# A change to a kernel

A Trainium2 kernel in Tile for eight cores. Each change is traced through the code before it is run; then its result is given, and at the end why.

## The inputs

From the reference program:

~~~python
kernel_name = 'mk_macaron_d1_jaxref_r8_138754'
~~~

The reference program's inputs, by name, type and shape, before any split over the cores:

~~~text
L0_attn_x: bfloat16 [2, 1024, 128]
L0_attn_Wq: bfloat16 [128, 128]
L0_attn_bq: bfloat16 [128]
L0_attn_Wk: bfloat16 [128, 1024]
L0_attn_bk: bfloat16 [1024]
L0_attn_Wv: bfloat16 [128, 1024]
L0_attn_bv: bfloat16 [1024]
L0_attn_Wo: bfloat16 [1024, 128]
L0_attn_bo: bfloat16 [128]
L0_attn_Wc: bfloat16 [8, 64]
L0_ffn_group_centroids: bfloat16 [8, 128]
L0_ffn_expert_centroids: bfloat16 [32, 128]
L0_ffn_bias: bfloat16 [32]
L0_ffn_wg: bfloat16 [32, 128, 256]
L0_ffn_wu: bfloat16 [32, 128, 256]
L0_ffn_wd: bfloat16 [32, 256, 128]
L0_ffn_sg: bfloat16 [128, 256]
L0_ffn_su: bfloat16 [128, 256]
L0_ffn_sd: bfloat16 [256, 128]
~~~

## The kernel

This version passes the check below.

~~~python
import contextlib
import numpy as np
import concourse.bass as bass
from concourse import mybir
F32 = mybir.dt.float32
BF = mybir.dt.bfloat16
AF = mybir.ActivationFunctionType
OP = mybir.AluOpType
AX = mybir.AxisListType
R8 = ("core_a", "core_b", "hbm")
GROUPS = [list(range(8))]
E, G, H, D = 32, 8, 256, 128
CAP = 320
def input_shard_spec():
    return {
        "L0_attn_x": (None, R8, None),
        "L0_attn_Wq": (None, R8),
        "L0_attn_bq": (R8,),
        "L0_attn_Wk": (None, R8),
        "L0_attn_Wv": (None, R8),
    }
def kernel(tc, ins, outs):
    nc = tc.nc
    st = contextlib.ExitStack()
    with st:
        cst = st.enter_context(tc.sbuf_pool(name="cst", bufs=1))
        sb = st.enter_context(tc.sbuf_pool(name="sb", bufs=1))
        ps = st.enter_context(tc.psum_pool(name="ps", bufs=1))
        dram = st.enter_context(tc.tile_pool(name="dram", bufs=3, space=bass.MemoryType.DRAM))
        def psA(name, shape=(128, 1024), dt=F32):
            return ps.tile(list(shape), dt, name=name, tag="A", bufs=3)
        def psX(name, shape, dt=F32):
            return ps.tile(list(shape), dt, name=name, tag="X", bufs=2)
        x_bf = cst.tile([128, 2, D], BF, name="x_bf")
        nc.sync.dma_start(out=x_bf[:], in_=ins["L0_attn_x"].rearrange("b p d -> p b d"))
        sgu = cst.tile([128, 2, H], BF, name="sgu")
        wg = cst.tile([128, E, H], BF, name="wg")
        wu = cst.tile([128, E, H], BF, name="wu")
        wd = cst.tile([128, E, 2, D], BF, name="wd")
        sd = cst.tile([128, 2, D], BF, name="sd")
        cent_bf = cst.tile([G + E, D], BF, name="cent_bf")
        nc.scalar.dma_start(out=cent_bf[0:G, :], in_=ins["L0_ffn_group_centroids"][:, :])
        nc.scalar.dma_start(out=cent_bf[G:, :], in_=ins["L0_ffn_expert_centroids"][:, :])
        nc.sync.dma_start(out=sgu[:, 0, :], in_=ins["L0_ffn_sg"][:, :])
        nc.sync.dma_start(out=sgu[:, 1, :], in_=ins["L0_ffn_su"][:, :])
        bias_bf = cst.tile([128, E], BF, name="bias_bf")
        nc.scalar.dma_start(out=bias_bf[:], in_=ins["L0_ffn_bias"][:].unsqueeze(0).broadcast_to([128, E]))
        def wload(c0, c1):
            a = nc.sync.dma_start(out=wg[:, c0:c1, :], in_=ins["L0_ffn_wg"][c0:c1].rearrange("e d h -> d e h"))
            b = nc.sync.dma_start(out=wu[:, c0:c1, :], in_=ins["L0_ffn_wu"][c0:c1].rearrange("e d h -> d e h"))
            return [a, b]
        def wdload(c0, c1):
            return [nc.sync.dma_start(
                out=wd[:, c0:c1, :, :], in_=ins["L0_ffn_wd"][c0:c1].rearrange("e (p j) d -> p e j d", j=2))]
        wload(0, 2)
        wload(2, 4)
        nc.sync.dma_start(out=sd[:], in_=ins["L0_ffn_sd"].rearrange("(p j) d -> p j d", j=2))
        tab = np.zeros((8, 8, 128), np.float32)
        for r in range(8):
            tab[r, :r, :] = 1.0
        tabd = nc.inline_tensor(tab)
        rmask = cst.tile([8, 128], F32, name="rmask")
        pid = nc.scalar.partition_id()
        nc.scalar.dma_start(out=rmask[:], in_=tabd[bass.ds(pid, 1), :, :].rearrange("o k m -> (o k) m"))
        idf = cst.tile([128, 128], F32, name="idf")
        nc.gpsimd.memset(idf[:], 0.0)
        nc.gpsimd.affine_select(out=idf[:], in_=idf[:], compare_op=OP.not_equal, fill=1.0, base=0,
                                pattern=[[-1, 128]], channel_multiplier=1)
        cpow = cst.tile([128, 2], F32, name="cpow")
        nc.vector.memset(cpow[:], -0.5)
        ones_bf = cst.tile([128, 128], BF, name="ones_bf")
        nc.vector.memset(ones_bf[:], 1.0)
        ones8 = cst.tile([8, 128], F32, name="ones8")
        nc.vector.memset(ones8[:], 1.0)
        idb = cst.tile([128, 128], BF, name="idb")
        nc.gpsimd.tensor_copy(out=idb[:], in_=idf[:])
        tri = cst.tile([128, 128], BF, name="tri")
        x0 = sb.tile([128, 2, D], F32, name="x0")
        nc.vector.tensor_copy(out=x0[:], in_=x_bf[:])
        def ln_stats(xt, bs, nm):
            n = len(bs)
            s6 = sb.tile([128, n, 6], F32, name="s6" + nm)
            mv = sb.tile([128, n, 2], F32, name="mv" + nm)
            rstd = sb.tile([128, n], F32, name="rstd" + nm)
            ve = sb.tile([128, n], F32, name="ve" + nm)
            for k, b in enumerate(bs):
                nc.vector.bn_stats(out=s6[:, k, :], in_=xt[:, b, :])
            for k, b in enumerate(bs):
                nc.vector.bn_aggr(out=mv[:, k, :], in_=s6[:, k, :])
            nc.vector.tensor_scalar(out=ve[:], in0=mv[:, :, 1], scalar1=1e-5, scalar2=None, op0=OP.add)
            nc.gpsimd.tensor_tensor(out=rstd[:], in0=ve[:], in1=cpow[:, 0:n], op=OP.pow)
            return mv, rstd
        ch = cst.tile([128, G + E], BF, name="ch")
        cl = cst.tile([128, G + E], BF, name="cl")
        def centroids():
            cent = sb.tile([G + E, D], F32, name="cent")
            cn = sb.tile([G + E, D], F32, name="cn")
            css = sb.tile([G + E, 1], F32, name="css")
            crn = sb.tile([G + E, 1], F32, name="crn")
            nc.vector.tensor_copy(out=cent[:], in_=cent_bf[:])
            nc.vector.tensor_tensor(out=cn[:], in0=cent[:], in1=cent[:], op=OP.mult)
            nc.vector.tensor_reduce(out=css[:], in_=cn[:], axis=AX.X, op=OP.add)
            nc.vector.tensor_scalar(out=css[:], in0=css[:], scalar1=1e-24, scalar2=None, op0=OP.max)
            nc.gpsimd.tensor_tensor(out=crn[:], in0=css[:], in1=cpow[0:G + E, 0:1], op=OP.pow)
            nc.vector.tensor_scalar(out=cn[:], in0=cent[:], scalar1=crn[:], scalar2=None, op0=OP.mult)
            pc = psX("pc", [128, G + E])
            nc.tensor.transpose(pc[:], cn[:], idf[0:G + E, 0:G + E])
            nc.scalar.copy(out=ch[:], in_=pc[:])
            nc.vector.tensor_tensor(out=cl[:], in0=pc[:], in1=ch[:], op=OP.subtract)
        class Moe:
            def __init__(self, xt, bs, nm, n_early, prior=None):
                self.xt, self.bs, self.nm, self.n_early, self.prior = xt, bs, nm, n_early, prior
                self.n = len(bs)
                self.W = 128 * self.n
                self.misc = psA if self.n == 2 else psX
                self.acc = {}
                self.nacc = {b: 0 for b in bs}
            def norm(self):
                nm, n, W, xt = self.nm, self.n, self.W, self.xt
                mv, rstd = ln_stats(xt, self.bs, nm)
                xh = sb.tile([128, n, D], F32, name="xh" + nm)
                for k, b in enumerate(self.bs):
                    nc.vector.tensor_scalar(out=xh[:, k, :], in0=xt[:, b, :], scalar1=mv[:, k, 0:1],
                                            scalar2=rstd[:, k:k + 1], op0=OP.subtract, op1=OP.mult)
                pT = self.misc("pT" + nm, [128, n, 128])
                for k in range(n):
                    nc.tensor.transpose(pT[:, k, :], xh[:, k, :], idf[:])
                pTf = pT[:].rearrange("p k t -> p (k t)")
                self.xT = sb.tile([128, W], BF, name="xT" + nm)
                self.xTl = sb.tile([128, W], BF, name="xTl" + nm)
                nc.scalar.copy(out=self.xT[:], in_=pTf)
                nc.vector.tensor_tensor(out=self.xTl[:], in0=pTf, in1=self.xT[:], op=OP.subtract)
                n2 = sb.tile([128, n], F32, name="n2" + nm)
                self.inv = sb.tile([128, n], F32, name="inv" + nm)
                nc.gpsimd.tensor_tensor(out=n2[:], in0=rstd[:], in1=rstd[:], op=OP.mult)
                nc.gpsimd.tensor_tensor(out=n2[:], in0=n2[:], in1=mv[:, :, 1], op=OP.mult)
                nc.gpsimd.tensor_scalar(out=n2[:], in0=n2[:], scalar1=float(D), scalar2=1e-24, op0=OP.mult, op1=OP.max)
                nc.gpsimd.tensor_tensor(out=self.inv[:], in0=n2[:], in1=cpow[:, 0:n], op=OP.pow)
            def route(self):
                nm, n = self.nm, self.n
                psc = self.misc("psc" + nm, [128, n, G + E])
                for k in range(n):
                    xk = self.xT[:, k * 128:(k + 1) * 128]
                    nc.tensor.matmul(psc[:, k, :], lhsT=xk, rhs=ch[:], start=True, stop=False)
                    nc.tensor.matmul(psc[:, k, :], lhsT=xk, rhs=cl[:], start=False, stop=False)
                    nc.tensor.matmul(psc[:, k, :], lhsT=self.xTl[:, k * 128:(k + 1) * 128], rhs=ch[:], start=False, stop=True)
                sc = psc
                t8 = sb.tile([128, n, 8], F32, name="t8" + nm)
                pen = sb.tile([128, n, G], F32, name="pen" + nm)
                bp = sb.tile([128, n, E], F32, name="bp" + nm)
                mk = sb.tile([128, n, E], F32, name="mk" + nm)
                e8 = sb.tile([128, n, 8], F32, name="e8" + nm)
                msk = sb.tile([128, n, E], BF, name="msk" + nm)
                self.msk = msk
                for k in range(n):
                    nc.vector.max(out=t8[:, k, :], in_=sc[:, k, 0:G])
                for k in range(n):
                    nc.vector.tensor_scalar(out=pen[:, k, :], in0=sc[:, k, 0:G], scalar1=t8[:, k, 3:4], scalar2=-1e9,
                                            op0=OP.is_lt, op1=OP.mult)
                for k in range(n):
                    nc.vector.tensor_tensor(
                        out=bp[:, k, :].rearrange("p (g q) -> p g q", q=4),
                        in0=bias_bf[:].rearrange("p (g q) -> p g q", q=4),
                        in1=pen[:, k, :].unsqueeze(2).broadcast_to([128, G, 4]), op=OP.add)
                for k in range(n):
                    nc.vector.scalar_tensor_tensor(out=mk[:, k, :], in0=sc[:, k, G:], scalar=self.inv[:, k:k + 1],
                                                   in1=bp[:, k, :], op0=OP.mult, op1=OP.add)
                for k in range(n):
                    nc.vector.max(out=e8[:, k, :], in_=mk[:, k, :])
                for k in range(n):
                    nc.vector.tensor_scalar(out=msk[:, k, :], in0=mk[:, k, :], scalar1=e8[:, k, 3:4], scalar2=None, op0=OP.is_ge)
                pct = self.misc("pct" + nm, [1, n * E])
                nc.tensor.matmul(pct[:], lhsT=ones_bf[:, 0:1], rhs=msk[:].rearrange("p k e -> p (k e)"), start=True, stop=True)
                cnt = sb.tile([1, n * E], F32, name="cnt" + nm)
                self.cnts = sb.tile([8, n * E], F32, name="cnts" + nm)
                nc.vector.tensor_copy(out=cnt[:], in_=pct[:])
                with tc.collective(replica_groups=GROUPS, shared_outs=[self.cnts[:]], sems=1) as cc:
                    (recv,) = cc.sems
                    inc = cc.remote_dma_broadcast_einops(self.cnts[:], cnt[:], remote_sem=recv, repeat="R p f -> S (R p) f")
                    cc.wait_inc(recv, inc, acquire=[self.cnts[:]])
                nb = sb.tile([128, n], F32, name="nb" + nm)
                nc.vector.tensor_scalar(out=nb[:], in0=e8[:, :, 0], scalar1=-0.5, scalar2=None, op0=OP.mult)
                th = sb.tile([128, n, E], F32, name="th" + nm)
                for k in range(n):
                    nc.scalar.activation(out=th[:, k, :], in_=mk[:, k, :], func=AF.Tanh, scale=0.5, bias=nb[:, k:k + 1])
                fl = lambda t: t[:].rearrange("p k e -> p (k e)")
                om = sb.tile([128, n, E], F32, name="om" + nm)
                ex = sb.tile([128, n, E], F32, name="ex" + nm)
                self.exs = sb.tile([128, n, E], F32, name="exs" + nm)
                den = sb.tile([128, n], F32, name="den" + nm)
                self.rden = sb.tile([128, n], F32, name="rden" + nm)
                nc.vector.tensor_scalar(out=om[:], in0=th[:], scalar1=-1.0, scalar2=1.0, op0=OP.mult, op1=OP.add)
                nc.vector.reciprocal(out=om[:], in_=om[:])
                nc.vector.scalar_tensor_tensor(out=fl(ex), in0=fl(th), scalar=1.0, in1=fl(om), op0=OP.add, op1=OP.mult)
                for k in range(n):
                    nc.vector.scalar_tensor_tensor(out=self.exs[:, k, :], in0=mk[:, k, :], scalar=e8[:, k, 3:4], in1=ex[:, k, :],
                                                   op0=OP.is_ge, op1=OP.mult, accum_out=den[:, k:k + 1])
                nc.vector.reciprocal(out=self.rden[:], in_=den[:])
            def gates(self):
                nm, n, W = self.nm, self.n, self.W
                pos = self.misc("pos" + nm, [128, n, E])
                for k, b in enumerate(self.bs):
                    mms = [(tri[:], self.msk[:, k, :]), (rmask[:], self.cnts[:, k * E:(k + 1) * E])]
                    if b == 1:
                        first = self.cnts[:, 0:E] if n == 2 else self.prior.cnts[:, 0:E]
                        mms.append((ones8[:], first))
                    for q, (l, r) in enumerate(mms):
                        nc.tensor.matmul(pos[:, k, :], lhsT=l, rhs=r, start=(q == 0), stop=(q == len(mms) - 1))
                fl = lambda t: t[:].rearrange("p k e -> p (k e)")
                gk = sb.tile([128, n, E], F32, name="gk" + nm)
                gate = sb.tile([128, n, E], BF, name="gate" + nm)
                nc.vector.scalar_tensor_tensor(out=fl(gk), in0=fl(pos), scalar=float(CAP), in1=fl(self.exs), op0=OP.is_lt, op1=OP.mult)
                nc.vector.tensor_tensor(out=gate[:], in0=gk[:], in1=self.rden[:].unsqueeze(2).broadcast_to([128, n, E]), op=OP.mult)
                pgt = self.misc("pgt" + nm, [E, n, 128], BF)
                for k in range(n):
                    nc.tensor.transpose(pgt[:, k, :], gate[:, k, :], idb[:])
                gT = sb.tile([E, W], BF, name="gT" + nm)
                nc.vector.tensor_copy(out=gT[:], in_=pgt[:].rearrange("e k t -> e (k t)"))
                gd = dram.tile([E, W], BF, name="gd" + nm)
                nc.sync.dma_start(out=gd[:], in_=gT[:])
                self.gb = sb.tile([128, E, W], BF, name="gb" + nm, tag="gb%d" % n)
                step = 8 if n == 2 else 16
                for c in range(0, E, step):
                    nc.sync.dma_start(out=self.gb[:, c:c + step, :],
                                      in_=gd[c:c + step, :].unsqueeze(0).broadcast_to([128, step, W]))
            def up(self, es, c0, c1, name, evac_u=False):
                w = c1 - c0
                m = len(es)
                N = m * 2 * w
                pa = psA("pa")
                pg = pa[:, 0:N].rearrange("p (e j t) -> p e j t", e=m, j=2)
                pu = pa[:, 512:512 + N].rearrange("p (e j t) -> p e j t", e=m, j=2)
                gated = es[0] is not None and es[0] >= self.n_early
                xg = None
                if gated:
                    xg = sb.tile([128, m, w], BF, name="xg", bufs=6)
                    e0 = es[0]
                    nc.gpsimd.tensor_tensor(out=xg[:], in0=self.xT[:, c0:c1].unsqueeze(1).broadcast_to([128, m, w]),
                                            in1=self.gb[:, e0:e0 + m, c0:c1], op=OP.mult)
                for k, e in enumerate(es):
                    wv_ = (sgu[:, 0, :] if e is None else wg[:, e, :]).rearrange("p (q j) -> p j q", j=2)
                    for j in range(2):
                        nc.tensor.matmul(pg[:, k, j, :], lhsT=wv_[:, j, :], rhs=self.xT[:, c0:c1], start=True, stop=True)
                for k, e in enumerate(es):
                    wv_ = (sgu[:, 1, :] if e is None else wu[:, e, :]).rearrange("p (q j) -> p j q", j=2)
                    for j in range(2):
                        nc.tensor.matmul(pu[:, k, j, :], lhsT=wv_[:, j, :], rhs=(xg[:, k, :] if gated else self.xT[:, c0:c1]),
                                         start=True, stop=True)
                s = sb.tile([128, 512], BF, name="s", bufs=4)
                nc.scalar.activation(out=s[:, 0:N], in_=pa[:, 0:N], func=AF.Silu)
                if es[0] is None or gated:
                    h = sb.tile([128, 512], BF, name="h", bufs=5)
                else:
                    h = sb.tile([128, 512], BF, name="hraw", bufs=20)
                if evac_u:
                    u = sb.tile([128, 512], BF, name="u", bufs=4)
                    nc.scalar.copy(out=u[:, 0:N], in_=pa[:, 512:512 + N])
                    nc.vector.tensor_tensor(out=h[:, 0:N], in0=s[:, 0:N], in1=u[:, 0:N], op=OP.mult)
                else:
                    nc.vector.tensor_tensor(out=h[:, 0:N], in0=s[:, 0:N], in1=pa[:, 512:512 + N], op=OP.mult)
                return h[:, 0:N].rearrange("p (e j t) -> p e j t", e=m, j=2), gated or es[0] is None
            def down(self, es, h, gated, c0, c1):
                w = c1 - c0
                m = len(es)
                if not gated:
                    hg = sb.tile([128, m, 2, w], BF, name="hg", bufs=3)
                    for k, e in enumerate(es):
                        nc.vector.tensor_tensor(out=hg[:, k], in0=h[:, k],
                                                in1=self.gb[:, e, c0:c1].unsqueeze(1).broadcast_to([128, 2, w]), op=OP.mult)
                    h = hg
                for k, e in enumerate(es):
                    for j in range(2):
                        wj = sd[:, j, :] if e is None else wd[:, e, j, :]
                        for t in range(w // 128):
                            b = self.bs[c0 // 128 + t]
                            if b not in self.acc:
                                self.acc[b] = psX("acc" + self.nm, [128, 128])
                            n = self.nacc[b]
                            nc.tensor.matmul(self.acc[b][:], lhsT=wj, rhs=h[:, k, j, t * 128:(t + 1) * 128],
                                             start=(n == 0), stop=(n == 2 * (E + 1) - 1))
                            self.nacc[b] += 1
            def finish(self, b, xo):
                accs = sb.tile([128, 128], F32, name="accs", bufs=2)
                nc.scalar.copy(out=accs[:], in_=self.acc[b][:])
                po = psX("po", [128, 128])
                nc.tensor.transpose(po[:], accs[:], idf[:])
                nc.vector.scalar_tensor_tensor(out=xo[:, b, :], in0=po[:], scalar=0.5, in1=self.xt[:, b, :], op0=OP.mult, op1=OP.add)
        x1 = sb.tile([128, 2, D], F32, name="x1")
        A = Moe(x0, [0, 1], "a", n_early=16)
        A.norm()
        centroids()
        nc.gpsimd.affine_select(out=tri[:], in_=ones_bf[:], compare_op=OP.is_gt, fill=0.0, base=0,
                                pattern=[[1, 128]], channel_multiplier=-1)
        A.route()
        wload(4, 8)
        wload(8, 12)
        pend = []
        def flush(M, lag, c0, c1):
            while len(pend) > lag:
                es, hh, gt = pend.pop(0)
                M.down(es, hh, gt, c0, c1)
        hs, gt = A.up([None], 0, 256, "hs")
        A.down([None], hs, gt, 0, 256)
        early = []
        for e in range(16):
            hh, gt = A.up([e], 0, 256, "hr", evac_u=(e % 2 == 1))
            early.append(([e], hh, gt))
            if e == 2:
                wdload(0, 8)
                wload(12, 16)
            if e == 4:
                A.gates()
                wload(16, 20)
                wdload(8, 16)
                wload(20, 24)
                wload(24, 28)
                wdload(16, 24)
                wload(28, 32)
                wdload(24, 32)
        SPLIT = 24
        for e in range(16, SPLIT):
            hh, gt = A.up([e], 0, 256, "hl", evac_u=(e % 2 == 1))
            pend.append(([e], hh, gt))
            for _ in range(2):
                if early:
                    es_, h_, g_ = early.pop(0)
                    A.down(es_, h_, g_, 0, 256)
            flush(A, 2, 0, 256)
        flush(A, 0, 0, 256)
        while early:
            es_, h_, g_ = early.pop(0)
            A.down(es_, h_, g_, 0, 256)
        wk = cst.tile([128, 128], BF, name="wk")
        wv = cst.tile([128, 128], BF, name="wv")
        wq = cst.tile([128, 16], BF, name="wq")
        bq = cst.tile([128, 2], BF, name="bq")
        wo = cst.tile([128, 8, D], BF, name="wo")
        bvT = cst.tile([128, 8], BF, name="bvT")
        bo = cst.tile([1, D], BF, name="bo")
        wcbd = cst.tile([128, 128], BF, name="wcbd")
        kw = cst.tile([128, 128], BF, name="kw")
        wqp = cst.tile([128, 2, 128], BF, name="wqp")
        bqp = cst.tile([128, 2], F32, name="bqp")
        kb = cst.tile([128, 1], F32, name="kb")
        bob = cst.tile([128, D], F32, name="bob")
        vsb = cst.tile([128, 16, 2, 65], BF, name="vsb")
        onef = cst.tile([1, 128], F32, name="onef")
        with nc.allow_non_contiguous_dma(reason="small weights"):
            nc.sync.dma_start(out=wk[:], in_=ins["L0_attn_Wk"][:, :])
            nc.sync.dma_start(out=wv[:], in_=ins["L0_attn_Wv"][:, :])
            nc.sync.dma_start(out=wq[:], in_=ins["L0_attn_Wq"][:, :])
            nc.sync.dma_start(out=wo[:], in_=ins["L0_attn_Wo"].rearrange("(r k) d -> k r d", k=128))
            nc.sync.dma_start(out=bvT[:], in_=ins["L0_attn_bv"].rearrange("(r k) -> k r", k=128))
            nc.sync.dma_start(out=bo[:], in_=ins["L0_attn_bo"][:].unsqueeze(0))
            nc.gpsimd.memset(wcbd[:], 0.0)
            nc.gpsimd.memset(bq[:], 0.0)
            for h in range(2):
                nc.sync.dma_start(out=wcbd[64 * h:64 * h + 64, 32 * h:32 * h + 8], in_=ins["L0_attn_Wc"].rearrange("d l -> l d"))
                nc.sync.dma_start(out=bq[32 * h:32 * h + 8, h:h + 1], in_=ins["L0_attn_bq"][8 * h:8 * h + 8].unsqueeze(1))
        nc.gpsimd.memset(wqp[:], 0.0)
        nc.gpsimd.memset(vsb[:, :, :, 64:65], 1.0)
        nc.gpsimd.memset(kb[:], 0.0)
        nc.gpsimd.memset(onef[:], 1.0)
        for h in range(2):
            nc.gpsimd.tensor_copy(out=wqp[:, h, 32 * h:32 * h + 8], in_=wq[:, 8 * h:8 * h + 8])
        nc.gpsimd.tensor_copy(out=bqp[:], in_=bq[:])
        pw = psA("pw", [128, 128], BF)
        nc.tensor.transpose(pw[:], wk[:], idb[:])
        wkT = sb.tile([128, 128], BF, name="wkT")
        nc.scalar.copy(out=wkT[:], in_=pw[:])
        pk = psA("pk", [128, 128])
        nc.tensor.matmul(pk[:], lhsT=wkT[:], rhs=wcbd[:], start=True, stop=True)
        nc.scalar.copy(out=kw[:], in_=pk[:])
        pb = psA("pb", [1, 128])
        for r in range(8):
            nc.tensor.matmul(pb[:], lhsT=bvT[:, r:r + 1], rhs=wo[:, r, :], start=(r == 0), stop=(r == 7))
        br = sb.tile([1, 128], F32, name="br")
        nc.vector.tensor_tensor(out=br[:], in0=pb[:], in1=bo[:], op=OP.add)
        pbb = psA("pbb", [128, 128])
        nc.tensor.matmul(pbb[:], lhsT=onef[:], rhs=br[:], start=True, stop=True)
        nc.scalar.copy(out=bob[:], in_=pbb[:])
        hT = [cst.tile([128, 128], BF, name=f"hT{b}") for b in range(2)]
        hA = [cst.tile([128, 8, 128], BF, name=f"hA{b}") for b in range(2)]
        x1b = sb.tile([128, 2, D], F32, name="x1b")
        def gather_h(b):
            mv, rstd = ln_stats(x1, [b], f"h{b}")
            xh = sb.tile([128, D], BF, name="xhb", bufs=2)
            nc.vector.tensor_scalar(out=xh[:], in0=x1[:, b, :], scalar1=mv[:, 0, 0:1],
                                    scalar2=rstd[:, 0:1], op0=OP.subtract, op1=OP.mult)
            pT = psX("pTb", [128, 128], BF)
            nc.tensor.transpose(pT[:], xh[:], idb[:])
            nc.vector.tensor_copy(out=hT[b][:], in_=pT[:])
            with tc.collective(replica_groups=GROUPS, shared_outs=[hA[b][:]], sems=1) as cc:
                (recv,) = cc.sems
                inc = cc.remote_dma_broadcast_einops(hA[b][:], hT[b][:], remote_sem=recv, repeat="R p f -> S p R f")
                cc.wait_inc(recv, inc, acquire=[hA[b][:]])
            nc.gpsimd.tensor_tensor(out=x1b[:, b, :], in0=x1[:, b, :], in1=bob[:], op=OP.add)
        for b in range(2):
            for e in range(SPLIT, E, 2):
                hh, gt = A.up([e, e + 1], b * 128, (b + 1) * 128, "hl")
                pend.append(([e, e + 1], hh, gt))
                flush(A, 2, b * 128, (b + 1) * 128)
            flush(A, 0, b * 128, (b + 1) * 128)
            A.finish(b, x1)
            gather_h(b)
        qm = [cst.tile([128, 8, 2, 128], BF, name=f"qm{b}") for b in range(2)]
        kt = [cst.tile([128, 1024], BF, name=f"kt{b}") for b in range(2)]
        yT = [cst.tile([128, 1024], BF, name=f"yT{b}") for b in range(2)]
        yTr = [cst.tile([128, 8, 128], BF, name=f"yTr{b}") for b in range(2)]
        def proj(b):
            hf = hA[b][:].rearrange("p r t -> p (r t)")
            pkk = psA("pkk")
            for c in range(2):
                nc.tensor.matmul(pkk[:, c * 512:(c + 1) * 512], lhsT=kw[:], rhs=hf[:, c * 512:(c + 1) * 512], start=True, stop=True)
            nc.scalar.activation(out=kt[b][:], in_=pkk[:], func=AF.Identity, bias=kb[:])
            for h in range(2):
                pq = psA("pq")
                for c in range(2):
                    nc.tensor.matmul(pq[:, c * 512:(c + 1) * 512], lhsT=wqp[:, h, :], rhs=hf[:, c * 512:(c + 1) * 512], start=True, stop=True)
                nc.vector.tensor_scalar(out=qm[b][:, :, h, :], in0=pq[:].rearrange("p (i t) -> p i t", i=8),
                                        scalar1=bqp[:, h:h + 1], scalar2=None, op0=OP.add)
            pv = psA("pv", [128, 8, 2, 64])
            for jj in range(8):
                nc.tensor.matmul(pv[:, jj, :, :].rearrange("p h l -> p (h l)"), lhsT=hf[:, jj * 128:(jj + 1) * 128],
                                 rhs=wv[:], start=True, stop=True)
            nc.vector.tensor_copy(out=vsb[:, b * 8:b * 8 + 8, :, 0:64], in_=pv[:])
        def attend(b, mid=None):
            blocks = [(i, j) for i in range(8) for j in range(i + 1)]
            where = {}
            todo = list(range(8))
            def finish(i):
                py = psX("py", [128, 2, 65])
                for h in range(2):
                    for j in range(i + 1):
                        pt, q = where[i, j]
                        nc.tensor.matmul(py[:, h, :], lhsT=pt[:, q, h, :], rhs=vsb[:, b * 8 + j, h, :],
                                         start=(j == 0), stop=(j == i))
                rs = sb.tile([128, 2], F32, name="rs", bufs=3)
                nc.vector.reciprocal(out=rs[:], in_=py[:, :, 64])
                ys = sb.tile([128, 2, 64], BF, name="ys", bufs=3)
                nc.vector.tensor_tensor(out=ys[:], in0=py[:, :, 0:64], in1=rs[:].unsqueeze(2).broadcast_to([128, 2, 64]), op=OP.mult)
                pyt = psX("pyt", [128, 128], BF)
                nc.tensor.transpose(pyt[:], ys[:].rearrange("p h l -> p (h l)"), idb[:])
                nc.vector.tensor_copy(out=yT[b][:, i * 128:(i + 1) * 128], in_=pyt[:])
            nch = len(blocks) // 4
            for c in range(nch + 2):
                if c < nch:
                    blk = blocks[c * 4:(c + 1) * 4]
                    pS = psA("pS", [128, 4, 256])
                    pt = sb.tile([128, 4, 2, 128], BF, name="pt", bufs=8)
                    for q, (i, j) in enumerate(blk):
                        where[i, j] = (pt, q)
                        nc.tensor.matmul(pS[:, q, :], lhsT=kt[b][:, j * 128:(j + 1) * 128],
                                         rhs=qm[b][:, i, :, :].rearrange("p h t -> p (h t)"), start=True, stop=True)
                    nc.scalar.activation(out=pt[:].rearrange("p n h t -> p n (h t)"), in_=pS[:], func=AF.Exp, scale=0.125)
                    for q, (i, j) in enumerate(blk):
                        if i == j:
                            nc.gpsimd.affine_select(out=pt[:, q, :, :], in_=pt[:, q, :, :], compare_op=OP.is_ge, fill=0.0,
                                                    base=0, pattern=[[0, 2], [1, 128]], channel_multiplier=-1)
                if mid is not None and c == 4:
                    mid()
                done = (c - 1) * 4
                while todo and (todo[0] + 1) * (todo[0] + 2) // 2 <= done:
                    finish(todo.pop(0))
        def exchange_y(b):
            with tc.collective(replica_groups=GROUPS, shared_outs=[yTr[b][:]], sems=1) as cc:
                (recv,) = cc.sems
                inc = cc.remote_dma_broadcast_einops(yTr[b][:], yT[b][:].rearrange("p (s f) -> p s f", s=8), remote_sem=recv,
                                                     rearrange="R p S f -> S p R f")
                cc.wait_inc(recv, inc, acquire=[yTr[b][:]])
        x2 = sb.tile([128, 2, D], F32, name="x2")
        def out_proj(b):
            pa = psX("pao", [128, 128])
            for r in range(8):
                nc.tensor.matmul(pa[:], lhsT=yTr[b][:, r, :], rhs=wo[:, r, :], start=(r == 0), stop=(r == 7))
            nc.vector.tensor_tensor(out=x2[:, b, :], in0=pa[:], in1=x1b[:, b, :], op=OP.add)
        proj(0)
        attend(0, mid=lambda: proj(1))
        exchange_y(0)
        NE0, NE1 = 16, 0
        C0 = Moe(x2, [0], "c", n_early=NE0)
        C1 = Moe(x2, [1], "d", n_early=NE1, prior=C0)
        out_proj(0)
        C0.norm()
        C0.route()
        C0.gates()
        attend(1)
        exchange_y(1)
        x3 = sb.tile([128, 2, D], F32, name="x3")
        xall = [cst.tile([128, 8, 128], BF, name=f"xall{b}") for b in range(2)]
        def emit_out(b):
            xb = sb.tile([128, 128], BF, name=f"xb{b}")
            nc.vector.tensor_copy(out=xb[:], in_=x3[:, b, :])
            with tc.collective(replica_groups=GROUPS, shared_outs=[xall[b][:]], sems=1) as cc:
                (recv,) = cc.sems
                inc = cc.remote_dma_broadcast_einops(xall[b][:], xb[:], remote_sem=recv, repeat="R p f -> S p R f")
                cc.wait_inc(recv, inc, acquire=[xall[b][:]])
            nc.sync.dma_start(out=outs[0][b].rearrange("(r p) d -> p r d", r=8), in_=xall[b][:])
        def run(M, b, between=None):
            hs, gt = M.up([None], 0, 128, "hs")
            M.down([None], hs, gt, 0, 128)
            early = []
            for e in range(0, M.n_early, 2):
                hh, gt = M.up([e, e + 1], 0, 128, "hr")
                early.append(([e, e + 1], hh, gt))
                if between is not None and e == 4:
                    between()
                    between = None
            for e in range(M.n_early, E, 2):
                hh, gt = M.up([e, e + 1], 0, 128, "hl")
                pend.append(([e, e + 1], hh, gt))
                if early:
                    es_, h_, g_ = early.pop(0)
                    M.down(es_, h_, g_, 0, 128)
                flush(M, 2, 0, 128)
            flush(M, 0, 0, 128)
            while early:
                es_, h_, g_ = early.pop(0)
                M.down(es_, h_, g_, 0, 128)
            M.finish(b, x3)
            emit_out(b)
        def prep1():
            out_proj(1)
            C1.norm()
            C1.route()
            C1.gates()
        run(C0, 0, between=prep1)
        run(C1, 1)
~~~

## The check

Each version is built for the chip and then run in the instruction-level simulator with its race detector on. The run must end, and the outputs must be finite and agree with the reference within bounds. A version can fail by a data race, a semaphore race, a deadlock, NaN or inf, wrong values, a read of memory that it has not written, or a refusal by the build. The simulator fills memory that was never written with NaN and refuses most reads of bytes that still belong to an earlier tile. Tile gives a tile its slot at its first write; tiles of one tag take their slots in the order in which the code first writes them, while other ready work may be reordered; a deadlock over slots is found when the kernel is built.

## Change 1, to the kernel above

~~~diff
--- before.py
+++ after.py
@@ -31,6 +31,10 @@
             return ps.tile(list(shape), dt, name=name, tag="A", bufs=3)
         def psX(name, shape, dt=F32):
             return ps.tile(list(shape), dt, name=name, tag="X", bufs=2)
+        def after(dmas, mm):
+            for d in dmas:
+                tc.add_manual_dep(d.ins, mm.ins.name, mybir.DependencyInfo(
+                    mybir.DependencyClass.Sync, mybir.DependencyReason.DATA), reason="pace the weight loads")
         x_bf = cst.tile([128, 2, D], BF, name="x_bf")
         nc.sync.dma_start(out=x_bf[:], in_=ins["L0_attn_x"].rearrange("b p d -> p b d"))
         sgu = cst.tile([128, 2, H], BF, name="sgu")
@@ -38,6 +42,14 @@
         wu = cst.tile([128, E, H], BF, name="wu")
         wd = cst.tile([128, E, 2, D], BF, name="wd")
         sd = cst.tile([128, 2, D], BF, name="sd")
+        warm = cst.tile([128, 512], BF, name="warm")
+        nc.vector.memset(warm[:], 0.0)
+        dum = cst.tile([128, 1], F32, name="dum")
+        nc.vector.memset(dum[:], 0.0)
+        nc.scalar.activation(out=dum[:], in_=dum[:], func=AF.Silu)
+        pwm = psA("pwm")
+        for _ in range(18):
+            nc.tensor.matmul(pwm[:, 0:512], lhsT=warm[:, 0:128], rhs=warm[:], start=True, stop=True)
         cent_bf = cst.tile([G + E, D], BF, name="cent_bf")
         nc.scalar.dma_start(out=cent_bf[0:G, :], in_=ins["L0_ffn_group_centroids"][:, :])
         nc.scalar.dma_start(out=cent_bf[G:, :], in_=ins["L0_ffn_expert_centroids"][:, :])
@@ -54,6 +66,8 @@
                 out=wd[:, c0:c1, :, :], in_=ins["L0_ffn_wd"][c0:c1].rearrange("e (p j) d -> p e j d", j=2))]
         wload(0, 2)
         wload(2, 4)
+        wload(4, 8)
+        wload(8, 12)
         nc.sync.dma_start(out=sd[:], in_=ins["L0_ffn_sd"].rearrange("(p j) d -> p j d", j=2))
         tab = np.zeros((8, 8, 128), np.float32)
         for r in range(8):
@@ -76,7 +90,6 @@
         nc.gpsimd.tensor_copy(out=idb[:], in_=idf[:])
         tri = cst.tile([128, 128], BF, name="tri")
         x0 = sb.tile([128, 2, D], F32, name="x0")
-        nc.vector.tensor_copy(out=x0[:], in_=x_bf[:])
         def ln_stats(xt, bs, nm):
             n = len(bs)
             s6 = sb.tile([128, n, 6], F32, name="s6" + nm)
@@ -97,26 +110,25 @@
             cn = sb.tile([G + E, D], F32, name="cn")
             css = sb.tile([G + E, 1], F32, name="css")
             crn = sb.tile([G + E, 1], F32, name="crn")
-            nc.vector.tensor_copy(out=cent[:], in_=cent_bf[:])
-            nc.vector.tensor_tensor(out=cn[:], in0=cent[:], in1=cent[:], op=OP.mult)
-            nc.vector.tensor_reduce(out=css[:], in_=cn[:], axis=AX.X, op=OP.add)
-            nc.vector.tensor_scalar(out=css[:], in0=css[:], scalar1=1e-24, scalar2=None, op0=OP.max)
+            nc.scalar.activation(out=cent[:], in_=cent_bf[:], func=AF.Square, accum_out=css[:])
+            nc.gpsimd.tensor_scalar(out=css[:], in0=css[:], scalar1=1e-24, scalar2=None, op0=OP.max)
             nc.gpsimd.tensor_tensor(out=crn[:], in0=css[:], in1=cpow[0:G + E, 0:1], op=OP.pow)
-            nc.vector.tensor_scalar(out=cn[:], in0=cent[:], scalar1=crn[:], scalar2=None, op0=OP.mult)
-            pc = psX("pc", [128, G + E])
+            nc.scalar.activation(out=cn[:], in_=cent_bf[:], func=AF.Copy, scale=crn[:])
+            pc = psA("pc", [128, G + E])
             nc.tensor.transpose(pc[:], cn[:], idf[0:G + E, 0:G + E])
             nc.scalar.copy(out=ch[:], in_=pc[:])
             nc.vector.tensor_tensor(out=cl[:], in0=pc[:], in1=ch[:], op=OP.subtract)
         class Moe:
-            def __init__(self, xt, bs, nm, n_early, prior=None):
+            def __init__(self, xt, bs, nm, n_early, prior=None, src=None):
                 self.xt, self.bs, self.nm, self.n_early, self.prior = xt, bs, nm, n_early, prior
+                self.src = xt if src is None else src
                 self.n = len(bs)
                 self.W = 128 * self.n
                 self.misc = psA if self.n == 2 else psX
                 self.acc = {}
                 self.nacc = {b: 0 for b in bs}
             def norm(self):
-                nm, n, W, xt = self.nm, self.n, self.W, self.xt
+                nm, n, W, xt = self.nm, self.n, self.W, self.src
                 mv, rstd = ln_stats(xt, self.bs, nm)
                 xh = sb.tile([128, n, D], F32, name="xh" + nm)
                 for k, b in enumerate(self.bs):
@@ -218,9 +230,9 @@
                 nc.vector.tensor_copy(out=gT[:], in_=pgt[:].rearrange("e k t -> e (k t)"))
                 gd = dram.tile([E, W], BF, name="gd" + nm)
                 nc.sync.dma_start(out=gd[:], in_=gT[:])
-                self.gb = sb.tile([128, E, W], BF, name="gb" + nm, tag="gb%d" % n)
+                self.gb = sb.tile([128, E, W], BF, name="gb" + nm, tag="gb%d" % n, bufs=3 - n)
                 step = 8 if n == 2 else 16
-                for c in range(0, E, step):
+                for c in ([16, 0, 24, 8] if n == 2 else [16, 0]):
                     nc.sync.dma_start(out=self.gb[:, c:c + step, :],
                                       in_=gd[c:c + step, :].unsqueeze(0).broadcast_to([128, step, W]))
             def up(self, es, c0, c1, name, evac_u=False):
@@ -244,7 +256,7 @@
                 for k, e in enumerate(es):
                     wv_ = (sgu[:, 1, :] if e is None else wu[:, e, :]).rearrange("p (q j) -> p j q", j=2)
                     for j in range(2):
-                        nc.tensor.matmul(pu[:, k, j, :], lhsT=wv_[:, j, :], rhs=(xg[:, k, :] if gated else self.xT[:, c0:c1]),
+                        self.last = nc.tensor.matmul(pu[:, k, j, :], lhsT=wv_[:, j, :], rhs=(xg[:, k, :] if gated else self.xT[:, c0:c1]),
                                          start=True, stop=True)
                 s = sb.tile([128, 512], BF, name="s", bufs=4)
                 nc.scalar.activation(out=s[:, 0:N], in_=pa[:, 0:N], func=AF.Silu)
@@ -276,9 +288,10 @@
                             if b not in self.acc:
                                 self.acc[b] = psX("acc" + self.nm, [128, 128])
                             n = self.nacc[b]
-                            nc.tensor.matmul(self.acc[b][:], lhsT=wj, rhs=h[:, k, j, t * 128:(t + 1) * 128],
+                            mm = nc.tensor.matmul(self.acc[b][:], lhsT=wj, rhs=h[:, k, j, t * 128:(t + 1) * 128],
                                              start=(n == 0), stop=(n == 2 * (E + 1) - 1))
                             self.nacc[b] += 1
+                            self.last = mm
             def finish(self, b, xo):
                 accs = sb.tile([128, 128], F32, name="accs", bufs=2)
                 nc.scalar.copy(out=accs[:], in_=self.acc[b][:])
@@ -286,50 +299,36 @@
                 nc.tensor.transpose(po[:], accs[:], idf[:])
                 nc.vector.scalar_tensor_tensor(out=xo[:, b, :], in0=po[:], scalar=0.5, in1=self.xt[:, b, :], op0=OP.mult, op1=OP.add)
         x1 = sb.tile([128, 2, D], F32, name="x1")
-        A = Moe(x0, [0, 1], "a", n_early=16)
+        A = Moe(x0, [0, 1], "a", n_early=16, src=x_bf)
         A.norm()
+        nc.gpsimd.tensor_copy(out=x0[:], in_=x_bf[:])
         centroids()
         nc.gpsimd.affine_select(out=tri[:], in_=ones_bf[:], compare_op=OP.is_gt, fill=0.0, base=0,
                                 pattern=[[1, 128]], channel_multiplier=-1)
         A.route()
-        wload(4, 8)
-        wload(8, 12)
         pend = []
         def flush(M, lag, c0, c1):
             while len(pend) > lag:
                 es, hh, gt = pend.pop(0)
                 M.down(es, hh, gt, c0, c1)
         hs, gt = A.up([None], 0, 256, "hs")
+        after(wload(12, 16), A.last)
         A.down([None], hs, gt, 0, 256)
-        early = []
+        early = [[], []]
         for e in range(16):
             hh, gt = A.up([e], 0, 256, "hr", evac_u=(e % 2 == 1))
-            early.append(([e], hh, gt))
-            if e == 2:
-                wdload(0, 8)
-                wload(12, 16)
-            if e == 4:
+            for b in range(2):
+                early[b].append(([e], hh[:, :, :, b * 128:(b + 1) * 128], gt))
+            if e == 3:
                 A.gates()
-                wload(16, 20)
-                wdload(8, 16)
-                wload(20, 24)
-                wload(24, 28)
-                wdload(16, 24)
-                wload(28, 32)
-                wdload(24, 32)
-        SPLIT = 24
-        for e in range(16, SPLIT):
-            hh, gt = A.up([e], 0, 256, "hl", evac_u=(e % 2 == 1))
-            pend.append(([e], hh, gt))
-            for _ in range(2):
-                if early:
-                    es_, h_, g_ = early.pop(0)
-                    A.down(es_, h_, g_, 0, 256)
-            flush(A, 2, 0, 256)
-        flush(A, 0, 0, 256)
-        while early:
-            es_, h_, g_ = early.pop(0)
-            A.down(es_, h_, g_, 0, 256)
+            if e == 5:
+                after(wload(16, 20), A.last)
+            if e == 9:
+                after(wdload(16, 20) + wdload(0, 4), A.last)
+            if e == 12:
+                after(wload(20, 24), A.last)
+            if e == 14:
+                after(wdload(20, 24) + wdload(4, 8), A.last)
         wk = cst.tile([128, 128], BF, name="wk")
         wv = cst.tile([128, 128], BF, name="wv")
         wq = cst.tile([128, 16], BF, name="wq")
@@ -345,40 +344,44 @@
         bob = cst.tile([128, D], F32, name="bob")
         vsb = cst.tile([128, 16, 2, 65], BF, name="vsb")
         onef = cst.tile([1, 128], F32, name="onef")
-        with nc.allow_non_contiguous_dma(reason="small weights"):
-            nc.sync.dma_start(out=wk[:], in_=ins["L0_attn_Wk"][:, :])
-            nc.sync.dma_start(out=wv[:], in_=ins["L0_attn_Wv"][:, :])
-            nc.sync.dma_start(out=wq[:], in_=ins["L0_attn_Wq"][:, :])
-            nc.sync.dma_start(out=wo[:], in_=ins["L0_attn_Wo"].rearrange("(r k) d -> k r d", k=128))
-            nc.sync.dma_start(out=bvT[:], in_=ins["L0_attn_bv"].rearrange("(r k) -> k r", k=128))
-            nc.sync.dma_start(out=bo[:], in_=ins["L0_attn_bo"][:].unsqueeze(0))
-            nc.gpsimd.memset(wcbd[:], 0.0)
-            nc.gpsimd.memset(bq[:], 0.0)
+        nc.gpsimd.memset(wcbd[:], 0.0)
+        nc.gpsimd.memset(bq[:], 0.0)
+        def attn_loads(mm):
+            def ld(**kw):
+                after([nc.sync.dma_start(**kw)], mm)
+            with nc.allow_non_contiguous_dma(reason="small weights"):
+                ld(out=wk[:], in_=ins["L0_attn_Wk"][:, :])
+                ld(out=wv[:], in_=ins["L0_attn_Wv"][:, :])
+                ld(out=wq[:], in_=ins["L0_attn_Wq"][:, :])
+                ld(out=wo[:], in_=ins["L0_attn_Wo"].rearrange("(r k) d -> k r d", k=128))
+                ld(out=bvT[:], in_=ins["L0_attn_bv"].rearrange("(r k) -> k r", k=128))
+                ld(out=bo[:], in_=ins["L0_attn_bo"][:].unsqueeze(0))
+                for h in range(2):
+                    ld(out=wcbd[64 * h:64 * h + 64, 32 * h:32 * h + 8], in_=ins["L0_attn_Wc"].rearrange("d l -> l d"))
+                    ld(out=bq[32 * h:32 * h + 8, h:h + 1], in_=ins["L0_attn_bq"][8 * h:8 * h + 8].unsqueeze(1))
+        def attn_setup():
+            nc.gpsimd.memset(wqp[:], 0.0)
+            nc.gpsimd.memset(vsb[:, :, :, 64:65], 1.0)
+            nc.gpsimd.memset(kb[:], 0.0)
+            nc.gpsimd.memset(onef[:], 1.0)
             for h in range(2):
-                nc.sync.dma_start(out=wcbd[64 * h:64 * h + 64, 32 * h:32 * h + 8], in_=ins["L0_attn_Wc"].rearrange("d l -> l d"))
-                nc.sync.dma_start(out=bq[32 * h:32 * h + 8, h:h + 1], in_=ins["L0_attn_bq"][8 * h:8 * h + 8].unsqueeze(1))
-        nc.gpsimd.memset(wqp[:], 0.0)
-        nc.gpsimd.memset(vsb[:, :, :, 64:65], 1.0)
-        nc.gpsimd.memset(kb[:], 0.0)
-        nc.gpsimd.memset(onef[:], 1.0)
-        for h in range(2):
-            nc.gpsimd.tensor_copy(out=wqp[:, h, 32 * h:32 * h + 8], in_=wq[:, 8 * h:8 * h + 8])
-        nc.gpsimd.tensor_copy(out=bqp[:], in_=bq[:])
-        pw = psA("pw", [128, 128], BF)
-        nc.tensor.transpose(pw[:], wk[:], idb[:])
-        wkT = sb.tile([128, 128], BF, name="wkT")
-        nc.scalar.copy(out=wkT[:], in_=pw[:])
-        pk = psA("pk", [128, 128])
-        nc.tensor.matmul(pk[:], lhsT=wkT[:], rhs=wcbd[:], start=True, stop=True)
-        nc.scalar.copy(out=kw[:], in_=pk[:])
-        pb = psA("pb", [1, 128])
-        for r in range(8):
-            nc.tensor.matmul(pb[:], lhsT=bvT[:, r:r + 1], rhs=wo[:, r, :], start=(r == 0), stop=(r == 7))
-        br = sb.tile([1, 128], F32, name="br")
-        nc.vector.tensor_tensor(out=br[:], in0=pb[:], in1=bo[:], op=OP.add)
-        pbb = psA("pbb", [128, 128])
-        nc.tensor.matmul(pbb[:], lhsT=onef[:], rhs=br[:], start=True, stop=True)
-        nc.scalar.copy(out=bob[:], in_=pbb[:])
+                nc.gpsimd.tensor_copy(out=wqp[:, h, 32 * h:32 * h + 8], in_=wq[:, 8 * h:8 * h + 8])
+            nc.gpsimd.tensor_copy(out=bqp[:], in_=bq[:])
+            pw = psA("pw", [128, 128], BF)
+            nc.tensor.transpose(pw[:], wk[:], idb[:])
+            wkT = sb.tile([128, 128], BF, name="wkT")
+            nc.scalar.copy(out=wkT[:], in_=pw[:])
+            pk = psA("pk", [128, 128])
+            nc.tensor.matmul(pk[:], lhsT=wkT[:], rhs=wcbd[:], start=True, stop=True)
+            nc.scalar.copy(out=kw[:], in_=pk[:])
+            pb = psA("pb", [1, 128])
+            for r in range(8):
+                nc.tensor.matmul(pb[:], lhsT=bvT[:, r:r + 1], rhs=wo[:, r, :], start=(r == 0), stop=(r == 7))
+            br = sb.tile([1, 128], F32, name="br")
+            nc.vector.tensor_tensor(out=br[:], in0=pb[:], in1=bo[:], op=OP.add)
+            pbb = psA("pbb", [128, 128])
+            nc.tensor.matmul(pbb[:], lhsT=onef[:], rhs=br[:], start=True, stop=True)
+            nc.scalar.copy(out=bob[:], in_=pbb[:])
         hT = [cst.tile([128, 128], BF, name=f"hT{b}") for b in range(2)]
         hA = [cst.tile([128, 8, 128], BF, name=f"hA{b}") for b in range(2)]
         x1b = sb.tile([128, 2, D], F32, name="x1b")
@@ -394,15 +397,35 @@
                 (recv,) = cc.sems
                 inc = cc.remote_dma_broadcast_einops(hA[b][:], hT[b][:], remote_sem=recv, repeat="R p f -> S p R f")
                 cc.wait_inc(recv, inc, acquire=[hA[b][:]])
-            nc.gpsimd.tensor_tensor(out=x1b[:, b, :], in0=x1[:, b, :], in1=bob[:], op=OP.add)
         for b in range(2):
-            for e in range(SPLIT, E, 2):
-                hh, gt = A.up([e, e + 1], b * 128, (b + 1) * 128, "hl")
+            c0, c1 = b * 128, (b + 1) * 128
+            for e in range(16, E, 2):
+                hh, gt = A.up([e, e + 1], c0, c1, "hl", evac_u=(e % 4 == 2))
                 pend.append(([e, e + 1], hh, gt))
-                flush(A, 2, b * 128, (b + 1) * 128)
-            flush(A, 0, b * 128, (b + 1) * 128)
+                if b == 0:
+                    if e == 16:
+                        after(wload(24, 28), A.last)
+                    if e == 18:
+                        after(wdload(24, 28) + wdload(8, 12), A.last)
+                    if e == 20:
+                        after(wload(28, 32), A.last)
+                    if e == 22:
+                        after(wdload(28, 32) + wdload(12, 16), A.last)
+                    if e == 26:
+                        attn_loads(A.last)
+                if b == 1 and e == 24:
+                    attn_setup()
+                if e >= 18:
+                    for _ in range(2):
+                        A.down(*early[b].pop(0), c0, c1)
+                flush(A, 2, c0, c1)
+            flush(A, 0, c0, c1)
+            while early[b]:
+                A.down(*early[b].pop(0), c0, c1)
             A.finish(b, x1)
             gather_h(b)
+        for b in range(2):
+            nc.gpsimd.tensor_tensor(out=x1b[:, b, :], in0=x1[:, b, :], in1=bob[:], op=OP.add)
         qm = [cst.tile([128, 8, 2, 128], BF, name=f"qm{b}") for b in range(2)]
         kt = [cst.tile([128, 1024], BF, name=f"kt{b}") for b in range(2)]
         yT = [cst.tile([128, 1024], BF, name=f"yT{b}") for b in range(2)]
~~~

### Trace

1. Hunks in order.
   - `after`: adds manual Sync dependencies between DMA instructions and a matmul.
   - `warm`, `dum`, `pwm`: 1024 B and 4 B of SBUF, one slot of tag A, 18 matmuls, one Silu.
   - `wload(4, 8)`, `wload(8, 12)` move to the front of the kernel.
   - The `x0` copy moves from VectorE to GpSimd, after `A.norm()`; `norm` reads `self.src`, which is `x_bf` for A.
   - `centroids`: Square with `accum_out`, Copy with `scale=crn[:]`; `pc` moves from tag X to tag A.
   - `gb`: `bufs=3 - n`, and a new order of chunks.
   - `self.last` records a matmul in `up` and `down`.
   - A's loops: 16 raw ups at width 256, then experts 16 to 31 in pairs per half; `early` is split by half; paced weight loads.
   - Attention loads and setup become functions; the `x1b` adds move after both halves.

2. Does `pwm` break the PSUM slots? Tag A is 3 slots of 4096 B, or 6 banks, and tag X is 2 banks, 8 in all. `pwm` writes columns 0:512, one bank per matmul, each with `start=True`. Nobody reads it, so its slot frees after the eighteenth matmul. `warm` and `dum` are both set by `memset` before their reads. No unwritten byte enters here.

3. `norm` on bf16. `bn_stats` reads `x_bf[:, b, :]` and writes fp32 `s6`; `tensor_scalar` takes bf16 input with two fp32 `[128,1]` scalars, and the Trainium skill says that only the two scalars must share a dtype. The old `x0` was an exact widening of `x_bf`, so the statistics keep their values. `finish` still reads `self.xt`, which is `x0`, and `nc.gpsimd.tensor_copy(out=x0[:], in_=x_bf[:])` precedes that read in the code. For C0 and C1, `src=None` gives `self.src = xt`, which is `x2`.

4. `centroids`. Could `css` hold NaN when the accumulator output lands? Square sums the row into `css` as an output; the Trainium skill describes the accumulator output as the fp32 results added along the free dimension, not as an update of the destination. GpSimd then clamps `css` and raises it to -0.5 with `cpow[0:40, 0:1]`. All of these operands are SBUF tiles starting at partition 0. Copy with a `[40,1]` scale gives `cent_bf * crn`, the former product. `cent` is now only scratch. `pc` is read by ScalarE, then by VectorE (one PSUM input beside SBUF `ch`). The arithmetic holds up to rounding.

5. `gb`. For n=2 the chunks 16, 0, 24, 8 of step 8 cover 0..31; for n=1 the chunks 16, 0 of step 16 do. Tag `gb2` has 1 buffer of 16384 B, tag `gb1` has 2 of 8192 B. Growth with `warm` is about 9 KiB. Does it still fit? Weights 49152; small constants about 4840; attention constants about 9090; hT, hA, qm, kt, yT, yTr, xall 29184; warm 1028: about 93300 B. In `sb`: hraw 20480, h 5120, s and u 8192, xg and hg 6144, gb 32768, pt 16384, the x tiles 5120, the rest about 16500: about 110700 B. The total is about 204000 B against about 212800 B usable (about 208 KiB), roughly 8 KiB spare, so this place holds.

6. Are the split halves legal shapes? `hh` is `[128,1,2,256]`; its slices are `[128,1,2,128]`. In `down`, w=128, m=1: `hg` is `[128,1,2,128]`, `h[:, k]` is `[128,2,128]`, and `gb[:, e, c0:c1]` broadcasts to `[128,2,128]`. The matmul reads `h[:, k, j, 0:128]` with t=0 only, and `b = self.bs[c0 // 128]`, 0 or 1. This matches the absolute `c0` used for `gb`. `up` with two experts has N=2*2*128=512, exactly one bank each for g and u.

7. Accumulation counts. Each half gets 2 matmuls from the shared expert, 16*2 from `early[b]`, 16*2 from experts 16..31: 66, and `stop` falls at n=65. Does every early item drain? For e=18..30 there are 7 trips of 2, so 14, and the `while` takes 2 more. Both accumulators start in the shared `A.down`, each in its own X bank, so neither `start` clears the other.

8. Slots. `hraw` holds A's 16 tiles into half 1, which frees them as its downs read them; 20 are allowed. `pend` peaks at 3 gated tiles of the 5 `h` slots; shared-expert `h` is gone early. In X, `acc[1]` holds one slot through half 0; `po` takes the slot of `acc[0]` after `accs` is copied, then `pTb` follows. `pc` no longer competes there. In half 1, `attn_setup` runs between ups and uses only A, with each tile evacuated before more than three are needed. No cyclic wait over slots shows.

9. Weights before first read. Gate/up: 0..11 at the start; 12..15 after the shared up; 16..19 at e=5; 20..23 at e=12; 24..27 after up(16); 28..31 after up(20). Down: 0..3 and 16..19 at e=9; 4..7 and 20..23 at e=14; 8..11 and 24..27 at e=18; 12..15 and 28..31 at e=22. Reads: early 0,1 at e=18; 8,9 at e=26; 12,13 at e=30; pend 16 at e=20; pend 24 at e=28. Every load precedes its readers in the code, so Tile's RAW tracking covers them.

10. Can the pacing lock SP? Each paced DMA waits for a matmul already traced, such as up(5), which needs `wg[5]` from an earlier load. `gd` and `gb` follow only `wload(12, 16)`, whose matmul needs `sgu`, `xT` and its slot. No awaited matmul needs a load behind its waiter. Were the edge read the other way, the matmul would wait for a DMA that fills fresh weight bytes (or, for `wcbd` and `bq`, bytes first set by GpSimd), which also makes no cycle. `wload` and `wdload` return lists, so `+` concatenates; `.ins` on the returned objects, and the `Sync` class, rest on the builder, whose lines are not visible.

11. Attention moves. `wcbd` and `bq` are zeroed before their partial DMAs. `attn_loads` is issued in half 0 at e=26, `attn_setup` in half 1 at e=24, after it. `ld(**kw)` shadows `kw` only inside `ld`. The old `x1b` add in `gather_h(0)` would now read `bob` before it is written; the add has moved after both halves, when `bob` and both parts of `x1` are written. `x1b` is next read in `out_proj(0)`, later. Collective order stays A's counts, gather 0, gather 1, and the same buffers are shared.

12. Weighing. No failure was reached. The riskiest new access is the late read of `bob` for `x1b`, closed by the loop placed after `attn_setup()`; next come the paced loads, closed by each anchor matmul needing only earlier loads. The remaining doubt is the builder's acceptance of the manual edges and of Copy with a pointer scale. The forecast is a pass.

Verdict before the run: it passes the check (chance of passing: 84 in 100).

### Result

The version passed the check.

## Why change 1 passed

A near version read memory that it had not written, or went out of bounds:

~~~text
concourse.bass_interp.WorkerFailure: Worker process crashed during simulation: 1 (exit code 1), 2 (exit code 1), 3 (exit code 1), 4 (exit code 1), 5 (exit code 1), 6 (exit code 1), 7 (exit code 1)
Worker 1 raised RuntimeError: Attempt to read data for sbuf tensor x0_171 (id: 23) accessed memory that's uninitialized
(The other workers' errors are in this exception's `raised`, and on stderr.)
~~~

From that version to this one:

~~~diff
--- before.py
+++ after.py
@@ -120,6 +120,7 @@
             nc.vector.tensor_tensor(out=cl[:], in0=pc[:], in1=ch[:], op=OP.subtract)
         class Moe:
-            def __init__(self, xt, bs, nm, n_early, prior=None):
+            def __init__(self, xt, bs, nm, n_early, prior=None, src=None):
                 self.xt, self.bs, self.nm, self.n_early, self.prior = xt, bs, nm, n_early, prior
+                self.src = xt if src is None else src
                 self.n = len(bs)
                 self.W = 128 * self.n
@@ -128,5 +129,5 @@
                 self.nacc = {b: 0 for b in bs}
             def norm(self):
-                nm, n, W, xt = self.nm, self.n, self.W, self.xt
+                nm, n, W, xt = self.nm, self.n, self.W, self.src
                 mv, rstd = ln_stats(xt, self.bs, nm)
                 xh = sb.tile([128, n, D], F32, name="xh" + nm)
@@ -299,5 +300,5 @@
                 nc.vector.scalar_tensor_tensor(out=xo[:, b, :], in0=po[:], scalar=0.5, in1=self.xt[:, b, :], op0=OP.mult, op1=OP.add)
         x1 = sb.tile([128, 2, D], F32, name="x1")
-        A = Moe(x0, [0, 1], "a", n_early=16)
+        A = Moe(x0, [0, 1], "a", n_early=16, src=x_bf)
         A.norm()
         nc.gpsimd.tensor_copy(out=x0[:], in_=x_bf[:])
@@ -397,5 +398,4 @@
                 inc = cc.remote_dma_broadcast_einops(hA[b][:], hT[b][:], remote_sem=recv, repeat="R p f -> S p R f")
                 cc.wait_inc(recv, inc, acquire=[hA[b][:]])
-            nc.gpsimd.tensor_tensor(out=x1b[:, b, :], in0=x1[:, b, :], in1=bob[:], op=OP.add)
         for b in range(2):
             c0, c1 = b * 128, (b + 1) * 128
@@ -414,4 +414,6 @@
                     if e == 26:
                         attn_loads(A.last)
+                if b == 1 and e == 24:
+                    attn_setup()
                 if e >= 18:
                     for _ in range(2):
@@ -423,5 +425,6 @@
             A.finish(b, x1)
             gather_h(b)
-        attn_setup()
+        for b in range(2):
+            nc.gpsimd.tensor_tensor(out=x1b[:, b, :], in0=x1[:, b, :], in1=bob[:], op=OP.add)
         qm = [cst.tile([128, 8, 2, 128], BF, name=f"qm{b}") for b in range(2)]
         kt = [cst.tile([128, 1024], BF, name=f"kt{b}") for b in range(2)]
~~~

The easiest place to break was the first read of `x0`. Its copy moved from a line before `A.norm()` to `nc.gpsimd.tensor_copy(out=x0[:], in_=x_bf[:])`, which the code writes after `A.norm()`. The passing version is safe because `A = Moe(x0, [0, 1], "a", n_early=16, src=x_bf)` makes `norm` take `self.src`, so its statistics and `xh` read the bf16 input that the DMA filled. The first remaining reader of `x0` is `self.xt[:, b, :]` in `finish`, which the code writes long after the copy.

The near version had the copy in the same late place but no `src`: `norm` took `self.xt`, which is `x0`. Its run stopped on "Attempt to read data for sbuf tensor x0_171 (id: 23) accessed memory that's uninitialized". The message names the tensor but not the instruction; the reader is likely the first `bn_stats` in `ln_stats`, since no earlier line of the code reads `x0`.

The deciding rule comes from the message and the stated check: a tile must be written before an instruction such as `bn_stats` reads it, and a write that the code places after a read does not serve that read. `x_bf` holds the same values as `x0`, because widening bf16 to fp32 is exact, so the normalisation is unchanged.

On a chip. No chip run of this version is shown, and a pass in the simulator leaves that open.

The trace in hindsight. The forecast was right. Step 3 decided it: it traced `norm` to `x_bf` and placed the `x0` copy before the read in `finish`. 

Step 12 ranked the read of `bob` as the riskiest access, while the near run stopped earlier, on `x0`; both reads are closed in the passing version. Recounted: 2 + 32 + 32 = 66 matmuls for each accumulator, 7 trips of 2 plus 2 drain 16 early items, and about 204000 B of about 212800 B leaves roughly 8 KiB.

The result settles the doubts of steps 10 and 12: the builder accepts the manual Sync edges and ScalarE Copy with `scale=crn[:]`. Step 10's remark on an edge read the other way rested on unseen builder lines and is not run.

To carry over. When a copy that first fills a tile is moved later, list every earlier reader of that tile, including those that reach it through an object's field such as `self.xt`, and check that each now reads a source already written.
